# A change to a kernel

A Trainium2 kernel in raw Bass. Each change is traced through the code before it is run; then its result is given, and at the end why.

## The inputs

From the reference program:

~~~python
kernel_name = 'mk_early_fusion_d1_tok_img1024_r4_497c3c'
~~~

The reference program's inputs, by name, type and shape:

~~~text
x: float32 [64, 3, 224, 224]
txt: float32 [64, 32, 256]
L0_tok_W1: float32 [768, 256]
L0_tok_b1: float32 [256]
L0_tok_W2: float32 [256, 256]
L0_tok_b2: float32 [256]
L0_attn_ln1_w: float32 [256]
L0_attn_Wq: float32 [256, 256]
L0_attn_Wk: float32 [256, 256]
L0_attn_Wv: float32 [256, 256]
L0_attn_rel_bias: float32 [32, 16]
L0_attn_scale: float32 [16]
L0_attn_Wo: float32 [256, 256]
L0_attn_ln2_w: float32 [256]
L0_attn_W1: float32 [256, 1024]
L0_attn_W2: float32 [1024, 256]
L0_ffn_Wr: float32 [256, 8]
L0_ffn_W1: float32 [8, 256, 1024]
L0_ffn_b1: float32 [8, 1024]
L0_ffn_W2: float32 [8, 1024, 256]
L0_ffn_b2: float32 [8, 256]
~~~

## The kernel

This version passes the check below. Parts that the changes do not touch are left out, as marked.

~~~python
import concourse.bass as bass
from concourse import mybir
from contextlib import ExitStack
import numpy as np
def relative_bucket_runs(distances, buckets, max_distance):
    exact = buckets // 2
    n = np.arange(1, distances, dtype=np.int32)
    large = exact + (np.log(n.astype(np.float32) / np.float32(exact))
                     / np.float32(np.log(max_distance / exact)) * np.float32(buckets - exact)).astype(np.int32)
    bucket = np.where(n < exact, n, np.minimum(large, buckets - 1))
    runs = []
    for d, k in zip(n.tolist(), bucket.tolist()):
# ... lines 13 to 17 left out
class Chain:
    def __init__(self, eng, sem, wait_apart):
        self.wait_apart = wait_apart
        self.eng, self.sem, self.base, self.n, self.loops = eng, sem, 0, 0, []
    def step(self, ins, apart=False):
        ins.then_inc(self.sem, 1)
        self.n += 1
        value = self.base + self.n
        if apart and not isinstance(value, int):
            value = self.eng.snap(self.eng.to_reg(value))
            self.wait_apart()
        self.eng.wait_ge(self.sem, value)
    def enter(self, trip, steps):
        self.loops.append((self.base, self.n, steps))
        self.base, self.n = trip * steps + (self.base + self.n), 0
# ... lines 33 to 36 left out
def early_fusion_kernel(nc, x, txt, tok_W1, tok_b1, tok_W2, tok_b2, ln1_w, Wq, Wk, Wv, rel_bias, scale, Wo,
# ... lines 38 to 40 left out
    B, C, IMG, _ = x.shape
    TXT, D = txt.shape[1], txt.shape[2]
    PS = 16
    GP = IMG // PS
    NP_ = GP * GP
    S = NP_ + TXT
    T = S // 2
    LASTP = NP_ - T
    N = B * S
    PAIRS = B // 2
    NT = 4
    W = NT * T
    NTILES = N // T
    H = scale.shape[0]
    HD = D // H
    HV = HD + 1
    HP = 64
    NBUCK = rel_bias.shape[0]
    KC = D // 128
    HID = W1.shape[1]
    MC = HID // 128
    NE = Wr.shape[1]
    CAP = max(4, -(-2 * N // NE))
    GROUPS = CAP // W
    SLOTC = CAP // T
    R = 128 // NE
    GT = NTILES // R
# ... lines 68 to 70 left out
    QW = S + T
# ... lines 72 to 76 left out
    xd = nc.dram_tensor("xn_rows", (N, XW), F32)
    zrow_d = nc.dram_tensor("bias_by_distance", (H, T, 2 * S - 1 + T), F32)
    mrow_d = nc.dram_tensor("bias_row_maximum", (H, S), F32)
    out_rows = out.rearrange("b s d -> (b s) d")
    ctx = ExitStack()
    with ctx:
        def sb(name, shape, dt=F32, stack=ctx):
            return stack.enter_context(nc.sbuf_tensor(name, shape, dt))
        def sem(name):
            return ctx.enter_context(nc.semaphore(name))
        logits = sb("logits", [T, NTILES, NE])
        ident = sb("ident", [128, 128])
        group_ones = sb("group_ones", [128, 128])
        earlier_ones = sb("earlier_ones", [128, 128])
        diff = sb("diff", [128, 128], I32)
        difff = sb("difff", [128, 128])
        neg_half = sb("neg_half", [T, 128])
        ln_eps = sb("ln_eps", [T, 128])
        rms_eps = sb("rms_eps", [T, 128])
        tok_p = sb("tok_p", [T, 1])
        tok_pi = sb("tok_pi", [T, 1], I32)
# ... lines 98 to 104 stand in the diff
        def s1(name, shape, dt=F32):
            return sb(name, shape, dt, p1)
        w1t = s1("w1t", [2 * KROW, HALF, D])
        w2t = s1("w2t", [128, KC, D])
# ... lines 109 to 111 left out
        wo = s1("wo", [128, KC, D])
        w1m = s1("w1m", [128, KC, HID])
        w2m = s1("w2m", [128, MC, D])
        wr = s1("wr", [128, KC, NE])
# ... lines 116 to 123 stand in the diff
        shift = s1("shift", [T, 2, H])
        img = [s1(f"img{b}", [2 * KROW, GP * IMG]) for b in range(2)]
        hid = s1("hid", [128, KC, 2 * NP_])
        h0 = s1("h0", [T, NT, D])
# ... lines 128 to 131 left out
        sqb = s1("sqb", [T, 2 * D])
        logitsT = sqb[0:NE, 0:W]
        ss = s1("ss", [T, NT, 2 * H])
        rn = s1("rn", [T, NT, 2 * H])
# ... lines 136 to 143 stand in the diff
        yn = s1("yn", [T, NT, D])
        yT = s1("yT", [128, KC, W])
        y2 = yn
        h0_copy = s1("h0_copy", [T, NT, D])
        hy = s1("hy", [T, NT, D])
        junk = s1("junk", [T, NT, D], BF16)
        hT = s1("hT", [128, MC, W])
# ... lines 151 to 205 left out
        def pb(name, shape):
            return ctx.enter_context(nc.psum_tensor(name, shape, F32))
        G = [pb(f"G{k}", [128, 512]) for k in range(2)]
        SC = [pb(f"SC{k}", [128, 2, 512]) for k in range(2)]
        Y = [pb(f"Y{k}", [128, 512]) for k in range(2)]
        tok_in, qkv_in, weights_in, consts_in = sem("tok_in"), sem("qkv_in"), sem("weights_in"), sem("consts_in")
        pool_consts = sem("pool_consts")
        zrow_ready, rows_out, toeplitz_in = sem("zrow_ready"), sem("rows_out"), sem("toeplitz_in")
        table_diff, table_exp, setup_done = sem("table_diff"), sem("table_exp"), sem("setup_done")
        img_in = [sem(f"img_in{b}") for b in range(2)]
        text_in = sem("text_in")
        filled = [sem(f"filled{k}") for k in range(2)]
        evacuated = [sem(f"evacuated{k}") for k in range(2)]
        ln1_stats, ln1_scales, xs_done = sem("ln1_stats"), sem("ln1_scales"), sem("xs_done")
# ... lines 220 to 225 stand in the diff
        h1_stored, xn2_stored = sem("h1_stored"), sem("xn2_stored")
        dve_step, pool_step = sem("dve_step"), sem("pool_step")
        exps_done, score_ready, score_stored = sem("exps_done"), sem("score_ready"), sem("score_stored")
        shifted = sem("shifted")
        scoreT_filled, counts_ready, counts_summed = sem("scoreT_filled"), sem("counts_ready"), sem("counts_summed")
        offs_ready, offs_summed, pos_ready, posT_filled, pos_copied = (
            sem("offs_ready"), sem("offs_summed"), sem("pos_ready"), sem("posT_filled"), sem("pos_copied"))
        phase2_init = sem("phase2_init")
        onehot_ready, onehot_used, list_filled, list_done = (
            sem("onehot_ready"), sem("onehot_used"), sem("list_filled"), sem("list_done"))
        idx_ready = sem("idx_ready")
        gathered = [sem(f"gathered{k}") for k in range(2)]
        scattered = [sem(f"scattered{k}") for k in range(2)]
        expert_in = [sem(f"expert_in{k}") for k in range(2)]
        fb2_in = sem("fb2_in")
        filled2 = [sem(f"filled2_{k}") for k in range(4)]
        evacuated2 = [sem(f"evacuated2_{k}") for k in range(4)]
        contrib_done = sem("contrib_done")
        squares_done, norms_summed, scales_ready = sem("squares_done"), sem("norms_summed"), sem("scales_ready")
        split_high, split_done = sem("split_high"), sem("split_done")
        h_high, h_split, x_high = sem("h_high"), sem("h_split"), sem("x_high")
        QKV = [("qk", 0), ("qk", 1), ("qk", 2), ("qk", 3), ("v", 0), ("v", 1)]
        BANKED = {
            "front": ([("xsT", 1)], [("xsT", 0)]),
# ... lines 250 to 267 stand in the diff
            "last": (BANKED["after"][0] + w1_blocks(0, 0, MC) + [("w2", 0), ("w2", 1)] + BANKED["router"],
                     BANKED["after"][1] + w1_blocks(1, 0, MC)),
        }
        class Part:
            def __init__(self, kind, i):
                self.kind, self.i, self.order = kind, i, ORDER[kind]
                count = lambda k: [len(blocks) for blocks in ORDER[k]]
                if kind == "first":
                    self.base = [0, 0]
                elif kind == "last":
# ... lines 278 to 280 left out
            def bank(self, *key):
                return 0 if key in self.order[0] else 1
# ... lines 283 to 285 left out
            def wait_filled(self, eng, *key):
                eng.wait_ge(filled[self.bank(*key)], self.count(*key))
            def wait_evacuated(self, eng, *key):
                eng.wait_ge(evacuated[self.bank(*key)], self.count(*key))
            def wait_free(self, eng, *key):
                k = self.bank(*key)
                n = self.order[k].index(key)
                if self.kind != "first" or n >= 1:
                    eng.wait_ge(evacuated[k], self.base[k] + n)
            def g(self, *key):
                return G[self.bank(*key)]
        pe = nc.tensor
        NG = H
        def pe_block(part, key, ins):
            ins.then_inc(filled[part.bank(*key)], 1)
# ... lines 301 to 318 left out
        def pe_tok2(part, j, b):
            if b == 0:
                if part.kind == "first":
                    for m in range(KC):
                        part.wait_evacuated(pe, "tok1", m)
                else:
                    for k in range(2):
                        pe.wait_ge(evacuated[k], part.base[k])
            part.wait_free(pe, "tok2", b)
            for half in range(2):
                n = T if half == 0 else LASTP
                at = b * NP_ + half * T
                for m in range(KC):
                    last = pe.matmul(part.g("tok2", b)[0:n, half * D:(half + 1) * D], hid[:, m, at:at + n],
                                     w2t[:, m, :], start=m == 0, stop=m == KC - 1)
            pe_block(part, ("tok2", b), last)
# ... lines 335 to 355 left out
        def pe_qkT(part, j, c):
# ... lines 357 to 361 left out
            dst = part.g(*key)[:, 0:W].bitcast(F16)
# ... lines 363 to 368 left out
        def pe_scores(part, j, g, first):
            b, pair = g // (H // 2), g % (H // 2)
            if b == 0:
                part.wait_evacuated(pe, "qkT", pair)
            if not (first and g < 2):
                pe.wait_ge(exp_done, NG * j + (g - 1))
            for hh in range(2):
                lo = HP * hh
                rows = slice(lo, lo + HP)
                o = b * S
                dst = SC[g % 2]
                pe.matmul(dst[0:T, hh, 0:S], qkT[rows, pair, 1, o:o + T], qkT[rows, pair, 0, o:o + S],
                          start=True, stop=True)
# ... lines 382 to 406 stand in the diff
                if m == 0:
                    part.wait_evacuated(pe, "y2T", c)
                last = pe.matmul(part.g("w1", m)[:, 0:W], w1m[:, c, m * 128:(m + 1) * 128], yT[:, c, :],
                                 start=c == 0, stop=c == KC - 1)
            pe_block(part, ("w1", m), last)
        def pe_w2(part, pieces):
            for n in pieces:
                b, t = n // 8, n // 4
                if n == 0:
                    for m in range(MC - 2, MC):
                        part.wait_evacuated(pe, "w1", m)
                if n % 8 == 0:
                    part.wait_free(pe, "w2", b)
                at = (t % 2) * D
                for m in range(2 * (n % 4), 2 * (n % 4) + 2):
                    last = pe.matmul(part.g("w2", b)[0:T, at:at + D], hT[:, m, t * T:(t + 1) * T], w2m[:, m, :],
                                     start=m == 0, stop=m == MC - 1)
                if n % 8 == 7:
                    pe_block(part, ("w2", b), last)
# ... lines 426 to 432 stand in the diff
            at = 0
            for slot, n in steps.items():
                SLOTS[slot].append(("next", m, range(at, at + n)))
                at += n
            assert at == 2 * HALF
        def pe_slot(part, j, slot):
# ... lines 439 to 444 stand in the diff
                    elif work[0] == "x2T":
                        pe_x2T(part, j - 1, work[1])
                    elif work[0] == "rtT":
                        pe_rtT(part, work[1])
                    elif work[0] == "rt":
                        pe_rt(part)
        def pe_attention(part, j):
            first = part.kind == "first"
            w2 = (lambda lo: None) if first else (lambda lo: pe_w2(part, range(lo, lo + 2)))
            w2(0)
            pe_qkT(part, j, 0)
            w2(2)
            pe_qkT(part, j, 1)
            pe_scores(part, j, 0, first)
            w2(4)
            pe_scores(part, j, 1, first)
            pe_qkT(part, j, 2)
            for g in range(NG):
                pe_slot(part, j, 2 * g)
                if g + 2 < NG:
# ... lines 465 to 473 stand in the diff
                pe_transposes(part, ("yT", c), lambda t: yn[:, t, c * 128:(c + 1) * 128])
        def pe_wo(part, j):
            for c in range(KC):
                part.wait_evacuated(pe, "yT", c)
            for b in range(2):
                part.wait_free(pe, "wo", b)
                for half in range(2):
                    t = 2 * b + half
                    for c in range(KC):
                        last = pe.matmul(part.g("wo", b)[0:T, half * D:(half + 1) * D], yT[:, c, t * T:(t + 1) * T],
# ... lines 484 to 494 left out
        def pe_rtT(part, c):
            part.wait_evacuated(pe, "x2T", c)
            if c == 0:
                part.wait_free(pe, "rtT", 0)
# ... lines 499 to 501 left out
        def pe_rt(part):
# ... lines 503 to 506 left out
            pe.wait_ge(evacuated[part.bank("rtT", 0)], copied)
# ... lines 508 to 525 left out
        def scale_at(tensor, kind, e, rows=128):
            flat = tensor[0:rows, :, :].rearrange("p k e -> p (k e)").bitcast(F32)
            at = e + kind * NE
            return flat[:, at:at + 1] if isinstance(at, int) else flat[:, bass.ds(at, 1)]
        def bank2(key):
            return (2 + BLK[key]) % 4
        def count2(n, key):
            return n * (NBLK // 4) + ((2 + BLK[key]) // 4 + 1)
        def wait_evacuated2(eng, n, key):
            eng.wait_ge(evacuated2[bank2(key)], count2(n, key) + 1)
# ... lines 536 to 542 stand in the diff
            for half in range(2):
                for c in range(C):
                    src = tok_W1[c * PS * PS:(c + 1) * PS * PS, :].rearrange("(y x) d -> y x d", x=PS)
                    lo = half * KROW + c * PS
                    sp.dma_start(w1t[lo:lo + PS, :, :], src[:, half * HALF:(half + 1) * HALF, :]).then_inc(tok_in, 16)
            def load_images(j):
                for b in range(2):
                    for half in range(2):
                        for c in range(C):
                            lo = half * KROW + c * PS
                            src = x[2 * j + b] if isinstance(j, int) else x[bass.ds(2 * j + b, 1)].rearrange("o c y x -> (o c) y x")
                            src = src[c].rearrange("(g r) x -> r g x", r=PS)
                            n = IMG - half * HALF
                            dst = img[b][lo:lo + PS, :].rearrange("p (g x) -> p g x", x=IMG)
                            sp.dma_start(dst[:, :, 0:n], src[:, :, half * HALF:]).then_inc(img_in[b], 16)
            def load_text(j):
                if not (isinstance(j, int) and j == 0):
                    sp.wait_ge(h0_kept, j)
                    sp.wait_ge(xa_done, j)
                src = txt[2 * j:2 * j + 2] if isinstance(j, int) else txt[bass.ds(2 * j, 2)]
                sp.dma_start(h0[LASTP:T, 1:NT:2, :], src.rearrange("b s d -> s b d")).then_inc(text_in, 16)
            def store_h1(part, j):
                part.wait_evacuated(sp, "w2", 1)
                dst = out_rows[bass.ds(j * W, W)] if not isinstance(j, int) else out_rows[j * W:(j + 1) * W]
                sp.dma_start(dst.rearrange("(t p) d -> p t d", p=T), hy[:, :, :]).then_inc(h1_stored, 16)
            def store_xn2(j):
                sp.wait_ge(xn2_done, j + 2)
                dst = xd[bass.ds(j * W, W), 0:D] if not isinstance(j, int) else xd[j * W:(j + 1) * W, 0:D]
                sp.dma_start(dst.rearrange("(t p) d -> p t d", p=T), xn2[:, :, :]).then_inc(xn2_stored, 16)
            load_images(0)
            sp.dma_start(w2t[:, :, :], tok_W2.rearrange("(c p) n -> p c n", p=128)).then_inc(tok_in, 16)
            sp.dma_start(b2t[:, :], tok_b2.partition_broadcast(T)).then_inc(tok_in, 16)
            load_text(0)
            for k, src in enumerate((Wq, Wk, Wv)):
                sp.dma_start(wqkv[:, :, k * D:(k + 1) * D], src.rearrange("(c p) n -> p c n", p=128)).then_inc(qkv_in, 16)
# ... lines 578 to 585 stand in the diff
            for k in range(2):
                h = k * (H // 2)
                m = mtmp[k][:, 0:H // 2 * QW].rearrange("p (h q) -> p h q", q=QW)
                sp.dma_start(bias_t[:, h:h + H // 2, 0:S], toep(h, S)).then_inc(toeplitz_in, 16)
                sp.dma_start(bias_t[:, h:h + H // 2, S:QW], toep(h, T)).then_inc(toeplitz_in, 16)
                sp.dma_start(m[:, :, 0:S], mx(h, 0, S)).then_inc(toeplitz_in, 16)
                sp.dma_start(m[:, :, S:QW], mx(h, T, T)).then_inc(toeplitz_in, 16)
            for dst, src in ((wo, Wo), (w1m, W1), (w2m, W2), (wr, Wr)):
                sp.dma_start(dst[:, :, :], src.rearrange("(c p) n -> p c n", p=128)).then_inc(weights_in, 16)
            first = Part("first", 0)
            first.wait_filled(sp, "tok1", 1)
            load_images(1)
            load_text(1)
            first.wait_filled(sp, "next", 1)
            load_images(2)
            with sp.Fori(1, PAIRS - 2) as i:
# ... lines 602 to 605 left out
                part.wait_filled(sp, "next", 1)
# ... lines 607 to 611 left out
            sp.wait_ge(phase2_init, 1)
            def load_expert(e):
                src = min(e, NE - 1)
                sp.dma_start(we1[e % 2][:, :, :], fW1[src].rearrange("(c p) n -> p c n", p=128)).then_inc(expert_in[e % 2], 16)
                sp.dma_start(we2[e % 2][:, :, :], fW2[src].rearrange("(c p) n -> p c n", p=128)).then_inc(expert_in[e % 2], 16)
            for e in range(2):
                load_expert(e)
            sp.dma_start(fb2b[:, :, :], fb2.partition_broadcast(T)).then_inc(fb2_in, 16)
            sp.wait_ge(score_ready, 1)
            sp.dma_start(xd[:, D:XW].rearrange("(t p) e -> p t e", p=T), score[:, :, :]).then_inc(score_stored, 16)
            for e in range(2, NE):
                sp.wait_ge(squares_done, 2 * (e - 1))
                load_expert(e)
            for e in range(2):
                sp.wait_ge(squares_done, 2 * (NE - 1 + e))
                load_expert(e)
            for e in range(2, NE + 1):
                sp.wait_ge(split_done, PIECES * (e - 1))
                load_expert(e)
            sp.wait_ge(h1_stored, 16 * (PAIRS + 1))
            sp.wait_ge(xn2_stored, 16 * (PAIRS + 1))
            sp.wait_ge(score_stored, 16)
# ... lines 634 to 640 stand in the diff
            for b in range(2):
                pe_tok2(part, 0, b)
            pe.wait_ge(setup_done, 1)
            pe_xsT(part, 0)
            pe_qkv(part, 0)
            pe_attention(part, 0)
            pe.wait_ge(weights_in, 16 * 4)
# ... lines 648 to 655 stand in the diff
                    pe_w1(part, m)
                pe_xsT(part, i)
                pe_w1(part, EARLY)
                pe_qkv(part, i)
                for m in range(EARLY + 1, MC):
                    pe_w1(part, m)
                pe_attention(part, i)
            with eng.Fori(1, PAIRS - 1) as i:
# ... lines 664 to 669 stand in the diff
            for m in range(MC):
                pe_w1(part, m)
            pe_w2(part, range(16))
            for c in range(KC):
                pe_x2T(part, PAIRS - 1, c)
# ... lines 675 to 682 left out
            with eng.Fori(0, 30) as k:
                pe.wait_ge(counts_ready, k + 1)
                pe.matmul(Y[1][:, 0:1], group_ones[:, :], cnt[:, 0:1], start=True, stop=True).then_inc(counts_summed, 1)
# ... lines 686 to 690 left out
            pe.matmul(Y[1][:, 2:3], earlier_ones[:, :], cnt[:, 2:3], start=True, stop=True).then_inc(offs_summed, 1)
            pe.wait_ge(offs_ready, 1)
            pe.matmul(Y[1][:, 3:4], earlier_ones[:, :], cnt[:, 3:4], start=True, stop=True).then_inc(offs_summed, 1)
# ... lines 694 to 722 left out
            def group(eb, half_n, k):
# ... lines 724 to 728 left out
                for b in range(2):
# ... lines 730 to 736 left out
                    for half in range(2):
                        t = 2 * b + half
                        for m in range(MC):
                            if t == 0:
                                pe.wait_ge(h_split, (n + 1) * MC + (m + 1))
# ... lines 742 to 766 left out
        def act_evacuate(part, key, dst, cols=W):
            part.wait_filled(act, *key)
            act.copy(dst, part.g(*key)[0:dst.shape[0], 0:cols]).then_inc(evacuated[part.bank(*key)], 1)
        @block.scalar
        def _(eng):
# ... lines 772 to 780 left out
            def qkT_evacuate(eng, part, c):
                part.wait_filled(eng, "qkT", c)
                eng.copy(qkT[:, c, :, :].rearrange("p s w -> p (s w)"),
                         part.g("qkT", c)[:, 0:W].bitcast(F16)).then_inc(evacuated[part.bank("qkT", c)], 1)
            def silu(part, key):
                part.wait_filled(act, *key)
                act.activation(hid[:, key[1], :], part.g(*key)[:, 0:2 * NP_], ACT.Silu,
                               bias=b1t[:, key[1]:key[1] + 1]).then_inc(evacuated[part.bank(*key)], 1)
# ... lines 789 to 791 left out
            def queries_keys(part, j):
# ... lines 793 to 796 left out
                for b in range(2):
                    part.wait_filled(act, "v", b)
                    src = part.g("v", b)[0:T, :].rearrange("p (t h d) -> p t h d", t=2, d=HD)
                    act.copy(v1[:, 2 * b:2 * b + 2, :, 0:HD], src).then_inc(evacuated[part.bank("v", b)], 1)
            def high_parts(j, tiles):
                for t in tiles:
                    act.wait_ge(qk_scaled, NT * j + (t + 1))
                    src = qkraw[:, t, :].rearrange("p (h d) -> p h d", d=HD)
                    act.copy(qkp[:, t, :, 0:HD], src).then_inc(qk_high, 1)
            def exps(part, j):
                first = part.kind == "first"
# ... lines 808 to 823 stand in the diff
                    for half in range(2):
                        t = 2 * b + half
                        last = act.activation(junk[:, t, :], y2[:, t, :], ACT.Square, scale=D ** -0.5,
                                              accum_out=ss2[:, t:t + 1])
                last.then_inc(y2_sums, 1)
            def y2_transposed(part):
                for c in range(KC):
                    act_evacuate(part, ("y2T", c), yT[:, c, :])
            def relu(part, ms):
                for m in ms:
                    part.wait_filled(act, "w1", m)
                    act.activation(hT[:, m, :], part.g("w1", m)[:, 0:W], ACT.Relu).then_inc(evacuated[part.bank("w1", m)], 1)
# ... lines 836 to 848 left out
            act.activation(bias_t[:, :, :], bias_t[:, :, :], ACT.Exp).then_inc(table_exp, 1)
# ... lines 850 to 875 left out
            act.activation(score[:, :, :], score[:, :, :], ACT.Exp).then_inc(exps_done, 1)
            for e in range(NE):
                act.wait_ge(expert_in[e % 2], 32 * (e // 2 + 1))
                for k, w in enumerate((we1, we2)):
                    if e or k:
                        act.wait_ge(squares_done, 2 * e + k)
                    src = w[e % 2][:, :, :].rearrange("p a b -> p (a b)")
# ... lines 883 to 891 left out
            for c in range(KC):
                act.wait_ge(filled2[c], 1)
                act.copy(xgT[:, 0, c, :], G2[c][:, 0:W]).then_inc(x_high, 1)
            def group(e, n, split):
# ... lines 896 to 902 left out
                act.wait_ge(h_split, (n + 1) * MC)
# ... lines 904 to 919 left out
            with eng.Fori(0, NE // 2) as E:
                for eb in range(2):
                    e = E * 2 + eb
                    with eng.Fori(0, GROUPS - 1) as g:
                        group(e, e * GROUPS + g, None)
                    act.wait_ge(expert_in[1 - eb], (E + (1 + eb)) * 32 + LOADS)
                    group(e, e * GROUPS + (GROUPS - 1), 1 - eb)
        dve = nc.vector
        @block.vector
# ... lines 929 to 941 stand in the diff
            step(dve.tensor_scalar(relb[:, :], relb[:, :], sc_col[:, 0:1], None, ALU.mult))
            for d, n, k in relative_bucket_runs(S, NBUCK, 128):
                last = dve.tensor_copy(zrow[:, S - 1 + d:S - 1 + d + n], relb[:, k:k + 1].to_broadcast([H, n]))
            step(last)
            dve.tensor_tensor_scan(mrow[:, 1:S], zrow[:, S:2 * S - 1], zrow[:, S:2 * S - 1], -3.0e38,
# ... lines 947 to 979 left out
            def evacuate(part, key, dst, cols=W):
                part.wait_filled(dve, *key)
                dve.tensor_copy(dst, part.g(*key)[0:dst.shape[0], 0:cols]).then_inc(evacuated[part.bank(*key)], 1)
            def stats(src, mv, done):
                for t in range(NT):
                    last = dve.bn_stats(st[:, t, :], src[:, t, :])
                step(last, apart=True)
                for t in range(NT):
                    last = dve.bn_aggr(mv[:, t, :], st[:, t, :])
                last.then_inc(done, 1)
            def front_a(part, j, first):
# ... lines 991 to 996 stand in the diff
                                      b2t[0:LASTP, :], ALU.add).then_inc(evacuated[part.bank("tok2", b)], 1)
                for b in range(2):
                    part.wait_evacuated(dve, "tok2", b)
# ... lines 1000 to 1014 left out
            def qk_norm(part, j):
# ... lines 1016 to 1035 left out
                for t in range(NT):
                    dve.wait_ge(qk_high, NT * j + (t + 1))
                    for s, at in ((0, HD), (H, 2 * HD)):
                        src = qkraw[:, t, s * HD:(s + H) * HD].rearrange("p (h d) -> p h d", d=HD)
                        dve.tensor_tensor(qkp[:, t, s:s + H, at:at + HD], src, qkp[:, t, s:s + H, 0:HD], ALU.subtract)
                    last = dve.tensor_copy(qkp[:, t, H:2 * H, HD:2 * HD], qkp[:, t, H:2 * H, 0:HD])
                last.then_inc(qk_normed, 1)
            def qkT_evacuate(part, c):
# ... lines 1044 to 1061 stand in the diff
                    dve.tensor_scalar(hT[:, m, :], part.g("w1", m)[:, 0:W], 0.0, None,
                                      ALU.max).then_inc(evacuated[part.bank("w1", m)], 1)
            def mlp_out(part, j, b):
                dve.wait_ge(r2_done, j + 1)
                dve.wait_ge(hy_done, 2 * (j + 1))
                part.wait_filled(dve, "w2", b)
                for half in range(2):
                    t = 2 * b + half
                    last = dve.scalar_tensor_tensor(hy[:, t, :], part.g("w2", b)[0:T, half * D:(half + 1) * D],
                                                    r2[:, t:t + 1], hy[:, t, :], ALU.mult, ALU.add)
                last.then_inc(evacuated[part.bank("w2", b)], 1)
                if b == 1:
                    part.wait_evacuated(dve, "w2", b)
# ... lines 1075 to 1084 left out
            def router_out(part, j):
                part.wait_filled(dve, "rt", 0)
                at = NT * j
                dst = logits[:, at:at + NT, :] if isinstance(j, int) else logits[:, bass.ds(at, NT), :]
                dve.tensor_copy(dst, part.g("rt", 0)[0:T, 0:NT * NE].rearrange(
                    "p (t e) -> p t e", e=NE)).then_inc(evacuated[part.bank("rt", 0)], 1)
            def tail(part, j):
                for b in range(2):
                    part.wait_filled(dve, "wo", b)
                    dve.tensor_tensor(y2[:, 2 * b:2 * b + 2, :], part.g("wo", b)[0:T, :].rearrange("p (t d) -> p t d", d=D),
                                      xa[:, 2 * b:2 * b + 2, :], ALU.add).then_inc(evacuated[part.bank("wo", b)], 1)
            def masked_probs(part, j):
                first = part.kind == "first"
                qkT_evacuate(part, 1)
# ... lines 1099 to 1112 stand in the diff
                        mlp_out(part, j - 1, 1)
                    if not first and g == 8:
# ... lines 1115 to 1123 stand in the diff
            qk_norm(part, 0)
            bias_table()
            masked_probs(part, 0)
            def iteration(part, i):
                front_a(part, i, False)
                tail(part, i - 1)
                front_b(part, i)
# ... lines 1131 to 1142 stand in the diff
            mlp_out(part, j, 1)
            second_norm(part, j)
            router_transposed(part)
            router_out(part, j)
            part.wait_evacuated(dve, "rt", 0)
            dve.wait_ge(h1_stored, 16 * (PAIRS + 1))
            dve.wait_ge(xn2_stored, 16 * (PAIRS + 1))
# ... lines 1150 to 1203 left out
            for k in range(2):
                src = SC[1][0:T, k, :].rearrange("p (g r e) -> p g r e", g=GT // 2, e=NE)
                dst = posi[:, :, :].rearrange("p (r g) e -> p g r e", g=GT)[:, k * (GT // 2):(k + 1) * (GT // 2)]
# ... lines 1207 to 1225 left out
            def close_list(e):
                dve.wait_ge(onehot_used, (e + 1) * GROUPS)
                step(dve.tensor_scalar(idx_t[:, :], Y[0][0:T, SLOTC:2 * SLOTC], float(T), None, ALU.mult))
                dst = idx_all[:, bass.ds(e * SLOTC, SLOTC)]
                dve.tensor_tensor(dst, idx_t[:, :], Y[0][0:T, 0:SLOTC], ALU.add).then_inc(list_done, 1)
# ... lines 1231 to 1249 left out
            def x_low(c, bank, n):
                dve.wait_ge(x_high, n * KC + (c + 1))
                dve.tensor_tensor(xgT[:, 1, c, :], G2[bank][:, 0:W], xgT[:, 0, c, :],
                                  ALU.subtract).then_inc(evacuated2[bank], 1)
# ... lines 1254 to 1258 left out
            def group(e, eb, half_n, k, q, last_of_expert):
                n = half_n * 2 + k
                def h_low(m):
                    dve.wait_ge(h_high, n * MC + (m + 1))
# ... lines 1263 to 1305 left out
        def _(eng):
            chain = Chain(pool, pool_step, lambda: wait_apart(pool))
            step = chain.step
            for s in (xn2_stored, h1_stored):
                pool.sem_inc(s, 16)
            for s in (xn2_done, contrib_done, *evacuated2):
                pool.sem_inc(s, 1)
            pool.sem_inc(h_split, MC)
# ... lines 1314 to 1328 stand in the diff
                pool.wait_ge(ln1_stats, j + 1)
                step(pool.tensor_tensor(lt[:, 0, :], mv1[:, :, 1], ln_eps[:, 0:NT], ALU.add))
                step(rsqrt(lt[:, 1, :], lt[:, 0, :], NT))
# ... lines 1332 to 1353 left out
            def high_parts_again(j):
                for t in range(NT):
# ... lines 1356 to 1360 left out
                    src = qkraw[:, t, 0:D].rearrange("p (h d) -> p h d", d=HD)
# ... lines 1362 to 1426 left out
            pool.wait_ge(h1_stored, 16 * (PAIRS + 1))
            pool.wait_ge(xn2_stored, 16 * (PAIRS + 1))
# ... lines 1429 to 1459 left out
~~~

## The check

Each version is built for the chip and then run in the instruction-level simulator with its race detector on. The run must end, and the outputs must be finite and agree with the reference within bounds. A version can fail by a data race, a semaphore race, a deadlock, NaN or inf, wrong values, a read of memory that it has not written, or a refusal by the build. The simulator fills memory that was never written with NaN and refuses most reads of bytes that still belong to an earlier tile.

## Change 1, to the kernel above

~~~diff
--- before.py
+++ after.py
@@ -98,7 +98,6 @@
         diff_low = sb("diff_low", [128, 128], I32)
         iota_i = sb("iota_i", [T, 128], I32)
         iota_b = sb("iota_b", [T, 128], BF16)
-        first_col = sb("first_col", [T, T])
         all_ones = sb("all_ones", [128, 128])
         fb1c = sb("fb1c", [128, NE, MC])
         p1 = ExitStack()
@@ -116,8 +115,6 @@
         lnw = s1("lnw", [128, 2, KC])
         relb = s1("relb", [H, NBUCK])
         sc_col = s1("sc_col", [H, 1])
-        zrow = s1("zrow", [H, 2 * S - 1])
-        mrow = s1("mrow", [H, S])
         bias_t = s1("bias_t", [T, H, QW])
         sc_bc = s1("sc_bc", [T, H])
         sc_q = s1("sc_q", [T, NT, H])
@@ -136,8 +133,10 @@
         qkp = s1("qkp", [T, NT, 2 * H, HP], F16)
         qkT = s1("qkT", [128, H // 2, 2, W], F16)
         v1 = s1("v1", [T, NT, H, HV])
-        p0 = [s1(f"p0_{k}", [T, 2, QW]) for k in range(2)]
-        pm = [s1(f"pm_{k}", [T, 2, QW]) for k in range(2)]
+        pr = [s1(f"pr_{k}", [T, 2, QW]) for k in range(4)]
+        zrow = pr[0][0:H, :, :].rearrange("p h q -> p (h q)")[:, 0:2 * S - 1]
+        mrow = pr[1][0:H, :, :].rearrange("p h q -> p (h q)")[:, 0:S]
+        yU = s1("yU", [128, 4, S])
         nwt = s1("nwt", [T, NT * 2 * H])
         ident_h = s1("ident_h", [T, T], F16)
         yrec = s1("yrec", [T, 2, H])
@@ -220,6 +219,7 @@
         qk_scaled, qk_high, qk_copied, qk_normed = sem("qk_scaled"), sem("qk_high"), sem("qk_copied"), sem("qk_normed")
         scores_done, exp_done, probs_done, pv_done, y_normed = (
             sem("scores_done"), sem("exp_done"), sem("probs_done"), sem("pv_done"), sem("y_normed"))
+        y_zeroed, y_copied, y_turned = sem("y_zeroed"), sem("y_copied"), sem("y_turned")
         h0_kept, xa_done = sem("h0_kept"), sem("xa_done")
         hy_done, y2_sums, r2_done = sem("hy_done"), sem("y2_sums"), sem("r2_done")
         ln2_stats, ln2_scales, xn2_done = sem("ln2_stats"), sem("ln2_scales"), sem("xn2_done")
@@ -250,18 +250,19 @@
             "qkv": ([("qk", 0), ("qk", 2), ("v", 0)], [("qk", 1), ("qk", 3), ("v", 1)]),
             "qkT": [("qkT", c) for c in range(H // 2)],
             "after": ([("yT", 1), ("wo", 0), ("y2T", 0)], [("yT", 0), ("wo", 1), ("y2T", 1)]),
+            "turn": [("yq", 0), ("yq", 1)],
             "router": [("x2T", 0), ("x2T", 1), ("rtT", 0), ("rt", 0)],
         }
         EARLY = 3
         w1_blocks = lambda k, lo, hi: [("w1", m) for m in range(lo, hi) if m % 2 == k]
         body = (
             [("tok2", 0)] + BANKED["after"][0] + w1_blocks(0, 0, EARLY) + BANKED["front"][0] + BANKED["qkv"][0]
-            + w1_blocks(0, EARLY, MC) + [("w2", 0), ("w2", 1)] + BANKED["router"],
-            [("yT", 0), ("tok2", 1)] + BANKED["after"][1][1:] + w1_blocks(1, 0, EARLY) + BANKED["front"][1]
+            + w1_blocks(0, EARLY, MC) + [("w2", 0), ("w2", 1)] + BANKED["turn"] + BANKED["router"],
+            [("tok2", 1)] + BANKED["after"][1] + w1_blocks(1, 0, EARLY) + BANKED["front"][1]
             + w1_blocks(1, EARLY, EARLY + 1) + BANKED["qkv"][1] + w1_blocks(1, EARLY + 1, MC) + BANKED["qkT"],
         )
         ORDER = {
-            "first": ([("tok1", 0), ("tok2", 0)] + BANKED["front"][0] + BANKED["qkv"][0] + [("next", 1)],
+            "first": ([("tok1", 0), ("tok2", 0)] + BANKED["front"][0] + BANKED["qkv"][0] + BANKED["turn"] + [("next", 1)],
                       [("tok1", 1), ("tok2", 1)] + BANKED["front"][1] + BANKED["qkv"][1] + BANKED["qkT"] + [("next", 0)]),
             "body": (body[0] + [("next", 1)], body[1] + [("next", 0)]),
             "final": body,
@@ -382,25 +383,39 @@
                 last = pe.matmul(dst[0:T, hh, S:QW], qkT[rows, pair, 1, o + T:o + S], qkT[rows, pair, 0, o + T:o + S],
                                  start=True, stop=True)
             last.then_inc(scores_done, 1)
-        def pe_pv(part, j, g, hh, first):
-            b, pair = g // (H // 2), g % (H // 2)
-            h = 2 * pair + hh
-            if hh == 0:
-                pe.wait_ge(probs_done, NG * j + (g + 1))
-            if h == 0:
-                if not (first and b == 0):
-                    pe.wait_ge(y_normed, 2 * j + b)
-                pe.matmul(Y[0][0:T, 0:H * HV], first_col[:, :], v1[:, 2 * b + 1, :, :].rearrange("p h d -> p (h d)"),
-                          start=True, stop=False, skip_group_check=True)
-            cols = slice(h * HV, (h + 1) * HV)
-            pe.matmul(Y[1][0:T, cols], pm[g % 2][:, hh, T:S], v1[:, 2 * b, h, :],
-                      start=h == 0, stop=False, skip_group_check=True)
-            pe.matmul(Y[1][0:T, cols], pm[g % 2][:, hh, S:QW], v1[:, 2 * b + 1, h, :],
-                      start=False, stop=h == H - 1, skip_group_check=True)
-            last = pe.matmul(Y[0][0:T, cols], pm[g % 2][:, hh, 0:T], v1[:, 2 * b, h, :],
-                             start=False, stop=h == H - 1, skip_group_check=True)
-            if hh == 1:
-                last.then_inc(pv_done, 1)
+        QUADS = H // 4
+        def pe_pv(part, j, u, first):
+            b, quad = u // QUADS, u % QUADS
+            bank, at = quad // 2, quad % 2 * S
+            if quad % 2 == 0 and not (first and b == 0):
+                pe.wait_ge(y_copied, 4 * j + (2 * b + bank - 1))
+            pe.wait_ge(probs_done, NG * j + 2 * (u + 1))
+            heads = [(4 * quad + i, pr[(2 * u + i // 2) % 4][:, i % 2, :], Y[bank][32 * i:32 * i + HV, at:at + S])
+                     for i in range(4)]
+            for h, p, y in heads:
+                pe.matmul(y, v1[:, 2 * b, h, :], p[:, 0:S], start=True, stop=False, skip_group_check=True)
+            for h, p, y in heads:
+                pe.matmul(y[:, T:S], v1[:, 2 * b + 1, h, :], p[:, S:QW], start=False, stop=False, skip_group_check=True)
+            for h, p, y in heads:
+                last = pe.matmul(y[:, 0:1], v1[:, 2 * b + 1, h, :], v1[:, 2 * b + 1, h, HD:HV], start=False, stop=True,
+                                 skip_group_check=True)
+            last.then_inc(pv_done, 1)
+        def pe_turn(part, j, t):
+            b, half = t // 2, t % 2
+            if half == 0:
+                pe.wait_ge(y_copied, 4 * j + 2 * (b + 1))
+            if b == 0:
+                part.wait_free(pe, "yq", half)
+                dst = part.g("yq", half)
+            else:
+                dst = SC[0][:, half, :]
+            for quad in range(QUADS):
+                last = pe.transpose(dst[0:T, quad * 128:(quad + 1) * 128], yU[:, quad, half * T:(half + 1) * T],
+                                    ident[:, :])
+            if b == 0:
+                pe_block(part, ("yq", half), last)
+            else:
+                last.then_inc(y_turned, 1)
         def pe_w1(part, m):
             part.wait_free(pe, "w1", m)
             for c in range(KC):
@@ -426,7 +441,8 @@
         SLOTS = {n: [] for n in range(2 * NG)}
         for n, slot in enumerate((0, 1, 3, 4, 5, 6, 7, 8, 9, 10)):
             SLOTS[slot].append(("w2", range(6 + n, 7 + n)))
-        for slot, work in ((20, ("x2T", 0)), (21, ("x2T", 1)), (22, ("rtT", 0)), (23, ("rtT", 1)), (25, ("rt", 0))):
+        for slot, work in ((17, ("yq", 0)), (20, ("yq", 1)), (21, ("x2T", 0)), (22, ("x2T", 1)), (23, ("rtT", 0)),
+                           (24, ("rtT", 1)), (28, ("rt", 0))):
             SLOTS[slot].append(work)
         for m, steps in ((0, {11: 2, 12: 1, 13: 2, 14: 2, 15: 1, 16: 3, 17: 1, 18: 2, 19: 1, 24: 1}),
                          (1, {26: 3, 27: 3, 28: 3, 29: 3, 30: 2, 31: 2})):
@@ -439,6 +455,8 @@
             for work in SLOTS[slot]:
                 if work[0] == "next" and part.kind != "final":
                     pe_tok1(part, ("next", work[1]), work[2], j + 1)
+                elif work[0] == "yq":
+                    pe_turn(part, j, work[1])
                 elif part.kind != "first":
                     if work[0] == "w2":
                         pe_w2(part, work[1])
@@ -465,9 +483,9 @@
                     pe_scores(part, j, g + 2, first)
                 if g + 3 < H // 2:
                     pe_qkT(part, j, g + 3)
-                pe_pv(part, j, g, 0, first)
                 pe_slot(part, j, 2 * g + 1)
-                pe_pv(part, j, g, 1, first)
+                if g % 2 == 1:
+                    pe_pv(part, j, g // 2, first)
         def pe_yT(part, j):
             pe.wait_ge(y_normed, 2 * (j + 1))
             for c in range(KC):
@@ -536,7 +554,7 @@
         def wait_free2(eng, n, key):
             eng.wait_ge(evacuated2[bank2(key)], n * (NBLK // 4) + ((2 + BLK[key]) // 4 + 1))
         def wait_apart(eng):
-            eng.wait_ge(pool_consts, 6)
+            eng.wait_ge(pool_consts, 5)
         block = ctx.enter_context(nc.Block())
         @block.sync
         def _(sp):
@@ -578,8 +596,8 @@
             sp.wait_ge(zrow_ready, 1)
             pitch = 2 * S - 1 + T
             sp.dma_start(bass.AP(zrow_d, 0, [[T * pitch, H], [pitch + 1, T], [1, 2 * S - 1]]),
-                         zrow[:, :].unsqueeze(1).to_broadcast([H, T, 2 * S - 1])).then_inc(rows_out, 16)
-            sp.dma_start(mrow_d[:, :], mrow[:, :]).then_inc(rows_out, 16)
+                         zrow.unsqueeze(1).to_broadcast([H, T, 2 * S - 1])).then_inc(rows_out, 16)
+            sp.dma_start(mrow_d[:, :], mrow).then_inc(rows_out, 16)
             sp.wait_ge(rows_out, 32)
             toep = lambda h, n: bass.AP(zrow_d, h * T * pitch + S - 1, [[pitch, T], [T * pitch, H // 2], [1, n]])
             mx = lambda h, o, n: bass.AP(mrow_d, h * S + o, [[0, T], [S, H // 2], [1, n]])
@@ -634,7 +652,8 @@
         @block.tensor
         def _(eng):
             pe.wait_ge(tok_in, 16 * (2 * C + 2))
-            pe.wait_ge(pool_consts, 6)
+            pe.wait_ge(pool_consts, 5)
+            pe.wait_ge(y_zeroed, 1)
             part = Part("first", 0)
             for m in range(KC):
                 pe_tok1(part, ("tok1", m), range(2 * HALF), 0)
@@ -648,8 +667,10 @@
             pe.wait_ge(setup_done, 2)
             def iteration(part, i):
                 pe_tok2(part, i, 0)
+                for t in range(2, NT):
+                    pe_turn(part, i - 1, t)
+                pe_tok2(part, i, 1)
                 pe_yT(part, i - 1)
-                pe_tok2(part, i, 1)
                 pe_wo(part, i - 1)
                 pe_y2T(part, i - 1)
                 for m in range(EARLY):
@@ -664,6 +685,8 @@
                 iteration(Part("body", i), i)
             iteration(Part("final", PAIRS - 1), PAIRS - 1)
             part = Part("last", PAIRS)
+            for t in range(2, NT):
+                pe_turn(part, PAIRS - 1, t)
             pe_yT(part, PAIRS - 1)
             pe_wo(part, PAIRS - 1)
             pe_y2T(part, PAIRS - 1)
@@ -808,16 +831,28 @@
                 qkT_evacuate(act, part, 0)
                 for g in range(NG):
                     act.wait_ge(scores_done, NG * j + (g + 1))
-                    if not (first and g < 2):
-                        act.wait_ge(probs_done, NG * j + (g - 1))
-                    act.activation(p0[g % 2][:, :, :], SC[g % 2][0:T, :, 0:QW], ACT.Exp).then_inc(exp_done, 1)
+                    if not (first and g < 4):
+                        act.wait_ge(pv_done, NG // 2 * j + (g // 2 - 1))
+                    act.activation(pr[g % 4][:, :, :], SC[g % 2][0:T, :, 0:QW], ACT.Exp).then_inc(exp_done, 1)
                     if g % 2 == 0 and g + 2 < H // 2:
                         qkT_evacuate(act, part, g + 2)
+                    if g % 4 == 1 and g > 1:
+                        y_copy(part, j, g // 4 - 1)
                     if not first and 11 <= g < 11 + KC:
                         x2_transposed(part, g - 11)
+                y_copy(part, j, 3)
                 if part.kind != "final":
                     for m in range(KC):
                         silu(part, ("next", m))
+            def y_copy(part, j, n):
+                b, bank = n // 2, n % 2
+                act.wait_ge(pv_done, NG // 2 * j + 2 * (n + 1))
+                if b == 1:
+                    part.wait_filled(act, "yq", 1)
+                elif part.kind != "first":
+                    act.wait_ge(y_turned, 2 * j)
+                act.copy(yU[:, 2 * bank:2 * bank + 2, :].rearrange("p q s -> p (q s)"),
+                         Y[bank][:, 0:2 * S]).then_inc(y_copied, 1)
             def squares(part):
                 for b in range(2):
                     part.wait_evacuated(act, "wo", b)
@@ -929,13 +964,15 @@
         def _(eng):
             chain = Chain(dve, dve_step, lambda: wait_apart(dve))
             step = chain.step
-            dve.wait_ge(pool_consts, 6)
+            dve.wait_ge(pool_consts, 5)
             dve.tensor_scalar(diff_low[:, :], diff[:, :], NE - 1, None, ALU.bitwise_and)
             step(dve.tensor_scalar(difff[:, :], diff[:, :], 128.0, None, ALU.is_gt))
             step(dve.tensor_scalar(group_ones[:, :], diff_low[:, :], 0.0, None, ALU.is_equal))
             dve.tensor_tensor(earlier_ones[:, :], difff[:, :], group_ones[:, :], ALU.mult)
             dve.tensor_copy(iota_b[:, :], iota_i[:, :])
             dve.tensor_copy(tok_p[:, :], tok_pi[:, :])
+            dve.memset(Y[0][:, :], 0.0)
+            dve.memset(Y[1][:, :], 0.0).then_inc(y_zeroed, 1)
             dve.memset(zrow[:, 0:S], -3.0e38)
             dve.memset(mrow[:, 0:1], 0.0)
             dve.wait_ge(consts_in, 16 * (6 + NE))
@@ -991,6 +1028,9 @@
                 if not first:
                     dve.wait_ge(h0_kept, j)
                 for b in range(2):
+                    if b == 1 and not first:
+                        for half in range(2):
+                            normalise_turned(j - 1, half)
                     part.wait_filled(dve, "tok2", b)
                     dve.tensor_tensor(h0[:, 2 * b, :], part.g("tok2", b)[0:T, 0:D], b2t[:, :], ALU.add)
                     dve.tensor_tensor(h0[0:LASTP, 2 * b + 1, :], part.g("tok2", b)[0:LASTP, D:2 * D],
@@ -1044,18 +1084,17 @@
                 part.wait_filled(dve, "qkT", c)
                 dve.tensor_copy(qkT[:, c, :, :].rearrange("p s w -> p (s w)"),
                                 part.g("qkT", c)[:, 0:W].bitcast(F16)).then_inc(evacuated[part.bank("qkT", c)], 1)
-            def normalise_outputs(j, b):
-                dve.wait_ge(pv_done, NG * j + (NG // 2) * (b + 1))
-                for half in range(2):
-                    y = Y[half][0:T, 0:H * HV].rearrange("p (h d) -> p h d", d=HV)
-                    last = dve.reciprocal(yrec[:, half, :], y[:, :, HD])
-                step(last)
-                for half in range(2):
-                    y = Y[half][0:T, 0:H * HV].rearrange("p (h d) -> p h d", d=HV)
-                    dst = yn[:, 2 * b + half, :].rearrange("p (h d) -> p h d", d=HD)
-                    last = dve.tensor_tensor(dst, y[:, :, 0:HD],
-                                             yrec[:, half, :].unsqueeze(2).to_broadcast([T, H, HD]), ALU.mult)
-                last.then_inc(y_normed, 1)
+            def normalise(src, t):
+                y = src[0:T, 0:H * 32].rearrange("p (h d) -> p h d", d=32)
+                step(dve.reciprocal(yrec[:, t % 2, :], y[:, :, HD]))
+                return dve.tensor_tensor(yn[:, t, :].rearrange("p (h d) -> p h d", d=HD), y[:, :, 0:HD],
+                                         yrec[:, t % 2, :].unsqueeze(2).to_broadcast([T, H, HD]), ALU.mult)
+            def normalise_early(part, half):
+                part.wait_filled(dve, "yq", half)
+                normalise(part.g("yq", half), half).then_inc(evacuated[part.bank("yq", half)], 1)
+            def normalise_turned(j, half):
+                dve.wait_ge(y_turned, 2 * j + (half + 1))
+                normalise(SC[0][:, half, :], 2 + half).then_inc(y_normed, 1)
             def relu(part, ms):
                 for m in ms:
                     part.wait_filled(dve, "w1", m)
@@ -1099,14 +1138,12 @@
                 for g in range(NG):
                     pair = g % (H // 2)
                     dve.wait_ge(exp_done, NG * j + (g + 1))
-                    if not (first and g < 2):
-                        dve.wait_ge(pv_done, NG * j + (g - 1))
-                    dve.tensor_tensor(pm[g % 2][:, :, :], p0[g % 2][:, :, :], bias_t[:, 2 * pair:2 * pair + 2, :],
+                    dve.tensor_tensor(pr[g % 4][:, :, :], pr[g % 4][:, :, :], bias_t[:, 2 * pair:2 * pair + 2, :],
                                       ALU.mult).then_inc(probs_done, 1)
                     if g % 2 == 0 and g + 3 < H // 2:
                         qkT_evacuate(part, g + 3)
-                    if g == NG // 2:
-                        normalise_outputs(j, 0)
+                    if g in (9, 11):
+                        normalise_early(part, (g - 9) // 2)
                     if not first and g == 1:
                         mlp_out(part, j - 1, 0)
                     if not first and g == 6:
@@ -1115,9 +1152,8 @@
                         second_norm(part, j - 1)
                     if not first and g == 12:
                         router_transposed(part)
-                    if not first and g == 13:
+                    if not first and g == 14:
                         router_out(part, j - 1)
-                normalise_outputs(j, 1)
             part = Part("first", 0)
             front_a(part, 0, True)
             front_b(part, 0)
@@ -1131,12 +1167,14 @@
                 qk_norm(part, i)
                 masked_probs(part, i)
             with eng.Fori(1, PAIRS - 1) as i:
-                chain.enter(i - 1, 25)
+                chain.enter(i - 1, 27)
                 iteration(Part("body", i), i)
             chain.leave(PAIRS - 2)
             iteration(Part("final", PAIRS - 1), PAIRS - 1)
             j = PAIRS - 1
             part = Part("last", PAIRS)
+            for half in range(2):
+                normalise_turned(j, half)
             tail(part, j)
             relu(part, range(4, MC))
             mlp_out(part, j, 0)
@@ -1314,15 +1352,13 @@
             step(pool.memset(ident[:, :], 0.0))
             pool.affine_select(out=ident[:, :], in_=ident[:, :], compare_op=ALU.not_equal, fill=1.0, base=0,
                                pattern=[[-1, 128]], channel_multiplier=1).then_inc(pool_consts, 1)
-            step(pool.memset(first_col[:, :], 0.0))
-            pool.memset(first_col[:, 0:1], 1.0).then_inc(pool_consts, 1)
             pool.memset(ln_eps[:, :], LN_EPS)
             pool.memset(rms_eps[:, :], RMS_EPS)
             pool.memset(neg_half[:, :], -0.5).then_inc(pool_consts, 1)
             pool.iota(diff[:, :], [[1, 128]], base=128, channel_multiplier=-1).then_inc(pool_consts, 1)
             pool.iota(iota_i[:, :], [[1, 128]], base=0, channel_multiplier=0).then_inc(pool_consts, 1)
             pool.iota(tok_pi[:, :], [[1, 1]], base=0, channel_multiplier=1).then_inc(pool_consts, 1)
-            pool.wait_ge(pool_consts, 6)
+            pool.wait_ge(pool_consts, 5)
             def rsqrt(dst, src, n):
                 return pool.tensor_tensor(dst, src, neg_half[0:T, 0:n], ALU.pow)
             def first_norm(j):
~~~

### Trace

1. Hunks in order.
 - Removes `first_col`, `zrow`, `mrow`, `p0`, `pm`. Adds four `pr` buffers, `zrow`/`mrow` as views of `pr[0]`/`pr[1]`, and `yU`.
 - Adds semaphores `y_zeroed`, `y_copied`, `y_turned`.
 - Bank 0 order gains `("yq",0)`, `("yq",1)` before the router blocks. Bank 1 now has `tok2` before `yT`.
 - `pe_pv` works per quad of heads into `Y[bank]`, transposed. New `pe_turn`.
 - `SLOTS`: `yq` at 17 and 20; `x2T` 21, 22; `rtT` 23, 24; `rt` moves from 25 to 28.
 - `pe_pv` moves to odd g. `pool_consts` drops from 6 to 5. DMAs read the views. The `tok2`/turn/`yT` order changes.
 - ACT: new `exps` waits and `y_copy`.
 - DVE: memsets of `Y`, `normalise_early`, `normalise_turned`, in-place masking, `router_out` at g 14, chain steps 25 to 27.
 - Pool: drops the `first_col` increment.

2. Sizes. `2 * NG` slots run to index 31, so NG = H = 16. `pe_w2(part, range(16))` with two m per piece gives MC = 8. D fills half of a 512-column bank, so D = 256, HD = 16, HV = 17, KC = 2, QUADS = 4. The step dictionaries sum to 16 and the assert gives HALF = 8. Space: in phase 1 the change adds 16S bytes and takes away 4(T + 3S - 1); with T = S/2 that is about 2S bytes of growth. The total cannot be formed from the printed lines.

3. Views. `zrow` needs 2S-1 of 2·QW = 3S columns and `mrow` needs S, so both fit. Can `exp` for g = 0 overwrite `zrow` before the DMA has read it? The toeplitz loads follow `sp.wait_ge(rows_out, 32)`. ACT's `bias_t` Exp depends on the table they load. It must precede `exps(0)`, because the old g = 2 wait on `probs_done` would otherwise never have been met. The exact lines of `bias_table` are left out, but the chain is consistent.

4. `pe_pv`. For quad q, head i uses `Y[bank][32 * i:32 * i + HV]`, which starts at 0, 32, 64 and 96: legal column tiles, in separate quadrants. Does `start=True` of the odd quad harm the even quad in the same bank? It clears bits, not data, and the even quad has finished accumulating. The third matmul adds the column sum of `v1` to query 0, multiplying by the ones column, as `first_col` did. Rows 17..31 of each quadrant are zeroed by the memsets behind `y_zeroed`, so the 128-row copy reads written bytes.

5. Counts of the new semaphores.
 - `y_copy` n waits for 8j + 2(n+1); quad u = 2n+1 gives exactly that `pv_done`.
 - Bank reuse waits for 4j + 2b + bank - 1: for j = 1, b = 0, bank 0 that is 3, the copy n = 2 of j = 0. Right.
 - `pr[g % 4]` reuse waits for 8j + g//2 - 1: at g = 4 it is 8j + 1, quad 0. Right.
 - `y_turned` reaches 2j after the turns of j-1, which is what the copy at b = 0 asks for.
 - `pool_consts` now has five increments: ident, `neg_half`, `diff`, `iota_i`, `tok_pi`.
 - Chain: two normalise steps become four per trip, so 25 + 2 = 27.

6. `yq` scheduling. At PE g = 8, slot 17 needs `y_copied` 4j+2. ACT copies n = 1 after exp 9, whose scores were issued at PE g = 7 and whose `pv_done` target, 8j+3, comes from PE g = 5. No cycle. `yq` 1 at slot 20 needs `yq` 0 evacuated, done by DVE at g = 9. `y_copy` n = 2 after exp 13 needs `yq` 1 filled at PE g = 10. Satisfied.

7. `SC[0]` reuse. `pe_turn` for t = 2, 3 follows `y_copied` 4j+4, which ACT raises after the last exp. The next scores come after `pe_yT`, whose `y_normed` wait covers the DVE reads. The two halves lie in different banks.

8. Router slots against `next`. In the body, bank 0 ends `..., ("w2",1), ("yq",0), ("yq",1), ("x2T",0), ("x2T",1), ("rtT",0), ("rt",0), ("next",1)`. The step table for m = 1 is unchanged: `(1, {26: 3, 27: 3, 28: 3, ...})`. So PE starts `("next", 1)` in slot 26 (g = 13), but now issues `rt` only in slot 28 (g = 14). Before, `rt` was in slot 25, ahead of 26. Is the bank handed over in order?

9. `wait_free` for `("next",1)` asks for `evacuated[0] >= base + n`, where n counts every earlier block of bank 0, `("rt",0)` included. The body of `pe_tok1` is left out. However, `wait_free` exempts exactly index 0 of the first part, which is `("tok1", m)`, a block only `pe_tok1` produces, so the wait belongs to that function's start.

10. Trip j = 0: the part is "first", whose bank 0 has no router blocks, so slot 26 waits only for `yq` 1 and passes. Trip j = 1: at slot 26 at most base + n - 1 evacuations can exist. The missing one is in `router_out`, which first does `part.wait_filled(dve, "rt", 0)`. That fill comes from `pe_rt` in slot 28, later on the same PE queue. DVE sits at g = 14, PE at slot 26, and neither moves. The middle trips would repeat it; the final part skips `next`.

11. Could the hidden function lack that wait? Then the first `next` matmuls would write `G[0]` while `rtT` is possibly still being read, and `rt` would later write the same bank mid-accumulation. That would be a race or wrong values, not a pass.

12. Ranking. The `yq`, `y_copied` and `y_turned` counts hold, and the aliases close. The moved `rt` slot breaks the bank order on the first body trip on every schedule. The expected failure is a deadlock between PE at slot 26 and DVE in `router_out`; a race on `G[0]` is the alternative if the unseen wait is absent.

Verdict before the run: it deadlocks (chance of passing: 4 in 100).

### Result

The version deadlocked.

~~~text
DeadlockException: Deadlock detected!
simulate(): machine quiescent with 18 timeline(s) still parked — deadlock:
  Core 0: PE waits for ACT, ACT waits for PE.
  The program has branches, so an instruction said to be still to come may never run.
  Core 0: PE is stuck at I-1252 (Matmult, kernel.py:316): evacuated0 (Sem116) is 28 and must be >= 29. ACT I-3179 (TensorCopy, kernel.py:792) adds 1 on each pass of its loop, and ACT is stuck in that loop at I-3398; 53 more instructions would add to it.
  Core 0: ACT is stuck at I-3398 (EventSemaphore, just before kernel.py:836): scores_done (Sem125) is 31 and must be >= 32. PE I-915 (Matmult, kernel.py:383) adds 1 on each pass of its loop, and PE is stuck in that loop at I-1252; 31 more instructions would add to it.
  Core 0: SP is stuck at I-7036 (FusedRegOps, just before kernel.py:575): filled0 (Sem114) is 28 and must be >= 30. PE I-720 (Matmult, kernel.py:333) adds 1 on each pass of its loop, and PE is stuck in that loop at I-1252; 53 more instructions would add to it.
  Core 0: PL is stuck at I-6382 (TensorTensor, kernel.py:1366): ln1_stats (Sem118) is 2 and must be >= 3. DVE I-4
~~~

## Trying a fix

Step 10 found this fault. PE's line, `evacuated0` 28 against 29, is `("next", 1)` in slot 26 lacking the evacuation of `("rt", 0)`, issued in slot 28. ACT's missing `scores_done` 32 lies behind PE. A repair must put `rt` before slot 26; slot 25 follows `rtT`.

~~~diff
--- before.py
+++ after.py
@@ -443,5 +443,5 @@
             SLOTS[slot].append(("w2", range(6 + n, 7 + n)))
         for slot, work in ((17, ("yq", 0)), (20, ("yq", 1)), (21, ("x2T", 0)), (22, ("x2T", 1)), (23, ("rtT", 0)),
-                           (24, ("rtT", 1)), (28, ("rt", 0))):
+                           (24, ("rtT", 1)), (25, ("rt", 0))):
             SLOTS[slot].append(work)
         for m, steps in ((0, {11: 2, 12: 1, 13: 2, 14: 2, 15: 1, 16: 3, 17: 1, 18: 2, 19: 1, 24: 1}),
~~~

With `rt` in slot 25, PE fills it after `router_transposed` at DVE g = 12. `router_out` at g = 14 needs the exp of g = 14, whose scores PE issued in its g = 12, before slot 25, so no cycle remains. No count or space changes. The remaining risk is a later fault that the deadlock hid, in the final part, the last part or phase 2; the printed waits there hold, so a pass is likely. Chance of passing: 91 in 100.

The patched version passed the check.

The run confirms that `rt` ahead of `next` cures the deadlock; the patched version was not run on a chip. It gives up only the later place of `rt`, since slot 25 is its place before the change; `router_out` stays at g = 14. The try's "must put `rt` before slot 26" is too strict, since `rt` need only be issued ahead of `("next", 1)`. In slot 26 itself `rt` would still come first, because the loop that adds the router blocks to `SLOTS` runs before the loop that adds `next`. Starting `("next", 1)` after slot 28 would keep the listed order too; neither was run. Two points of the forecast rest partly on left-out lines: `pe_rt` following `router_transposed`, and the waits of the last part and phase 2.

## Why change 1 failed

The rule comes from the code's cumulative `wait_free` counts on PE's ordered stream: a block waits for the evacuation of all blocks listed before it in its bank. PE must therefore issue them in that order. Before the change, slot 25 kept `rt` ahead of slot 26. A chip would hang too: the Trainium skill's page on debugging hangs lists unsatisfiable semaphore waits as a cause.

The trace in hindsight. The forecast of the trace was right. Steps 8 to 10 decided it. Step 9 rested on left-out lines, inferring from the index 0 exemption in `wait_free` that the unseen `pe_tok1` waits there; the stuck Matmult confirms it. The result settles step 11's doubt, since the wait does exist. Step 10's place for DVE, "sits at g = 14", fits the counts but is not shown by the printed message; the pass of the patched version shows that `router_out` at g = 14 was not itself at fault. Step 10's claim that middle trips would repeat the block was not run.

To carry over. When a work item moves between slots of an in-order engine, compare the new issue order with the per-bank block order behind its cumulative semaphore counts: no block may be issued ahead of one listed before it in that bank.
